# A change to a kernel

A Trainium2 kernel in raw Bass. Each change is traced through the code before it is run; then its result is given, and at the end why.

## The inputs

From the reference program:

~~~python
kernel_name = 'mk_decoder_postln_d1_seqx_r4_506d6e'
~~~

The reference program's inputs, by name, type and shape:

~~~text
x: float32 [32, 128, 256]
ctx_1024: float32 [32, 128, 256]
L0_attn_W_xproj: float32 [96, 256]
L0_attn_W_dt: float32 [256, 64]
L0_attn_b_dt: float32 [256]
L0_attn_A_log: float32 [256, 16]
L0_xattn_Wq: float32 [256, 256]
L0_xattn_Wk: float32 [256, 256]
L0_xattn_Wv: float32 [256, 256]
L0_xattn_Wo: float32 [256, 256]
L0_xattn_ln_gamma: float32 [256]
L0_xattn_ln_beta: float32 [256]
L0_ffn_Wg: float32 [256, 8]
L0_ffn_W1: float32 [8, 256, 1024]
L0_ffn_b1: float32 [8, 1024]
L0_ffn_W2: float32 [8, 1024, 256]
L0_ffn_b2: float32 [8, 256]
~~~

## The kernel

This version passes the check below. Parts that the changes do not touch are left out, as marked.

~~~python
from contextlib import ExitStack
import numpy as np
import concourse.bass as bass
from concourse import mybir
F32 = mybir.dt.float32
BF16 = mybir.dt.bfloat16
F32R = mybir.dt.float32r
I32 = mybir.dt.int32
ALU = mybir.AluOpType
ACT = mybir.ActivationFunctionType
AX = mybir.AxisListType
ds = bass.ds
P = 128
BATCH, SEQ, D = 32, 128, 256
T = BATCH * SEQ
KH = D // P
NT = T // P
NS, R = 16, 64
HEADS, DK = 16, 16
EXPERTS, FF = 8, 1024
TOPK = min(max(int(T * 2 / EXPERTS), 1), T)
EPS = 1e-5
ROW = D + EXPERTS
GB = 4
GT = GB * SEQ
GROUPS = T // GT
# ... lines 27 to 33 stand in the diff
    dve.tensor_tensor(part[:, 0, :], even, odd, ALU.add)
    dve.tensor_tensor(part[:, 1, :], even, odd, ALU.subtract)
    dve.tensor_tensor(part[:, 2, :], stats[:, :, 2], stats[:, :, 5], ALU.add).then_inc(done, 1)
    dve.wait_ge(done, 3 * before + 1)
    dve.tensor_scalar(mean[:], part[:, 0, :], 0.5, None, ALU.mult)
    dve.scalar_tensor_tensor(part[:, 3, :], part[:, 1, :], 0.25, part[:, 1, :], ALU.mult, ALU.mult).then_inc(done, 1)
    dve.wait_ge(done, 3 * before + 2)
    dve.scalar_tensor_tensor(var[:], part[:, 2, :], 1.0 / D, part[:, 3, :], ALU.mult, ALU.add).then_inc(done, 1)
class Scope:
    def __init__(self, nc, ctx, tag):
        self.nc, self.ctx, self.tag = nc, ctx, tag
        self.sems = []
    def sb(self, name, shape, dt=F32):
        return self.ctx.enter_context(self.nc.sbuf_tensor(f"{self.tag}_{name}", shape, dt))
    def ps(self, name, shape, dt=F32):
        return self.ctx.enter_context(self.nc.psum_tensor(f"{self.tag}_{name}_ps", shape, dt))
    def sem(self, name):
        self.sems.append(self.ctx.enter_context(self.nc.semaphore(f"{self.tag}_{name}")))
        return self.sems[-1]
def scan_phase(nc, x1, ident, xT_dram, w_proj_dram, w_bc_dram, w_dt_dram, b_dt_dram, a_log_dram, bc_dram, attention):
    with ExitStack() as ctx:
        s = Scope(nc, ctx, "scan")
        w_proj = s.sb("w_proj", [P, KH, R])
        w_bc = s.sb("w_bc", [P, KH, 2 * NS])
        w_dt = s.sb("w_dt", [R, D])
        b_dt = s.sb("b_dt", [P, KH])
        a_log = s.sb("a_log", [P, KH, NS])
        a_exp = s.sb("a_exp", [P, KH, NS])
        a_neg = s.sb("a_neg", [P, KH, NS])
        xT = [s.sb(f"xT{i}", [P, KH, GT]) for i in range(2)]
        rows = s.sb("rows", [2 * NS, GT])
        dt_low = s.sb("dt_low", [R, GT])
        z_abs = s.sb("z_abs", [P, KH, GT])
        z_exp = s.sb("z_exp", [P, KH, GT])
        z_log = s.sb("z_log", [P, KH, GT])
        z_pos = s.sb("z_pos", [P, KH, GT])
# ... lines 70 to 75 stand in the diff
        c_sb = s.sb("c_sb", [P, RING, GT])
        hc = s.sb("hc", [P, RING, KH, GT])
        yT = s.sb("yT", [P, KH, GT])
        stats = s.sb("stats", [P, GB, 6])
        moment = s.sb("moment", [P, GB, 2])
        shift = s.sb("shift", [P, GB])
        ln_var = s.sb("ln_var", [P, GB])
        rstd = s.sb("rstd", [P, GB])
        eps = s.sb("eps", [P, 1])
        dx_ps = [s.ps(f"dx{i}", [P, 512]) for i in range(KH)]
        drive_ps = [s.ps(f"drive{i}", [P, 512]) for i in range(KH)]
        y_ps = [s.ps(f"y{i}", [P, 512]) for i in range(KH)]
        m_ps = [s.ps(f"m{i}", [P, 512]) for i in range(2)]
        proj_loaded = s.sem("proj_loaded")
        const_loaded = s.sem("const_loaded")
        x_loaded = [s.sem(f"x_loaded{i}") for i in range(2)]
        zeroed = s.sem("zeroed")
        a_ready = s.sem("a_ready")
        proj_ready = s.sem("proj_ready")
        dt_copied = s.sem("dt_copied")
        rows_ready = s.sem("rows_ready")
        rows_stored = s.sem("rows_stored")
        b_loaded = [s.sem(f"b_loaded{i}") for i in range(RING)]
        c_loaded = [s.sem(f"c_loaded{i}") for i in range(RING)]
        z_ready = s.sem("z_ready")
        z_abs_ready = s.sem("z_abs_ready")
        z_exp_ready = s.sem("z_exp_ready")
        z_log_ready = s.sem("z_log_ready")
        z_pos_ready = s.sem("z_pos_ready")
        delta_ready = s.sem("delta_ready")
        dx_ready = s.sem("dx_ready")
        dx_copied = s.sem("dx_copied")
        decay_ready = s.sem("decay_ready")
# ... lines 109 to 114 stand in the diff
        y_started = s.sem("y_started")
        y_copied = s.sem("y_copied")
        turned = s.sem("turned")
        stats_ready = s.sem("stats_ready")
        stats_seen = s.sem("stats_seen")
        mv_ready = s.sem("mv_ready")
        shift_ready = s.sem("shift_ready")
        lv_ready = s.sem("lv_ready")
        rstd_ready = s.sem("rstd_ready")
        normed = s.sem("normed")
        consts = 4
# ... lines 126 to 134 stand in the diff
                sp.dma_start(w_proj[:], w_proj_dram).then_inc(proj_loaded, 16)
                sp.dma_start(w_bc[:], w_bc_dram).then_inc(proj_loaded, 16)
                sp.dma_start(xT[0][:], xT_dram[:, :, 0:GT]).then_inc(x_loaded[0], 16)
                sp.dma_start(w_dt[:], w_dt_dram).then_inc(const_loaded, 16)
                sp.dma_start(b_dt[:], b_dt_dram).then_inc(const_loaded, 16)
                sp.dma_start(a_log[:], a_log_dram).then_inc(const_loaded, 16)
                sp.dma_start(ident[0][:], ident[1]).then_inc(const_loaded, 16)
                def store_rows(i, par):
                    g = 2 * i + par
                    sp.wait_ge(rows_ready, g + 1)
# ... lines 145 to 154 stand in the diff
                            sp.wait_ge(drive_ready, dve_drives(back, m))
                    sp.dma_start(b_sb[:, n % RING, :], bc_dram[par, n:n + 1, :].broadcast_to([P, GT])).then_inc(b_loaded[n % RING], 16)
                def load_c(i, par, n):
                    g = 2 * i + par
                    if n == 0:
                        sp.wait_ge(rows_stored, 16 * (g + 1))
                    sp.wait_ge(hc_ready, STEPS * g + n + 1)
                    sp.dma_start(c_sb[:, n % RING, :], bc_dram[par, NS + n:NS + n + 1, :].broadcast_to([P, GT])
                                 ).then_inc(c_loaded[n % RING], 16)
                def group(i, par, fetch, final=False):
                    g = 2 * i + par
                    for n in range(STEPS):
                        if n == STEPS - RING - 1 and not final:
                            store_rows(i + par, 1 - par)
                        ahead = n + RING
                        if ahead < STEPS:
                            load_b(i, par, ahead)
                        elif not final:
                            load_b(i + par, 1 - par, ahead - STEPS)
                        ahead = n + RING - 1
                        if ahead < STEPS:
                            load_c(i, par, ahead)
                        elif not final:
                            load_c(i + par, 1 - par, ahead - STEPS)
                        if n == STEPS - 2 and fetch:
                            sp.wait_ge(y_started, g + 1)
                            sp.wait_ge(dx_ready, g + 1)
                            sp.dma_start(xT[par][:], xT_dram[:, :, ds((g + 2) * GT, GT)]).then_inc(x_loaded[par], 16)
                store_rows(0, 0)
                for n in range(RING):
                    load_b(0, 0, n, first=True)
                sp.dma_start(xT[1][:], xT_dram[:, :, GT:2 * GT]).then_inc(x_loaded[1], 16)
                for n in range(RING - 1):
                    load_c(0, 0, n)
                attention.load(sp)
                with sp.Fori(0, GROUPS // 2 - 1) as i:
                    group(i, 0, True)
                    group(i, 1, True)
                group(GROUPS // 2 - 1, 0, False)
                group(GROUPS // 2 - 1, 1, False, final=True)
            @block.tensor
            def _(pe):
                def project(i, par, first=False):
                    g = 2 * i + par
                    pe.wait_ge(x_loaded[par], 16 * (i + 1))
                    if not first:
                        pe.wait_ge(normed, g + 1)
                    for k in range(KH):
                        pe.matmul(m_ps[1][0:2 * NS, :], w_bc[:, k, :], xT[par][:, k, :], start=(k == 0), stop=(k == KH - 1))
                    for k in range(KH):
                        last = pe.matmul(m_ps[0][0:R, :], w_proj[:, k, :], xT[par][:, k, :], start=(k == 0), stop=(k == KH - 1))
                    last.then_inc(proj_ready, 1)
                def step_size(g):
                    pe.wait_ge(dt_copied, g + 1)
                    pe.wait_ge(rows_ready, g + 1)
                    for k in range(KH):
                        last = pe.matmul(m_ps[k][:], w_dt[:, k * P:(k + 1) * P], dt_low[:], start=True, stop=True)
                    last.then_inc(z_ready, 1)
                def add_state(q, n):
                    pe.wait_ge(hc_ready, q + 1 + RING)
                    for k in range(KH):
                        last = pe.matmul(y_ps[k][:], ident[0][:], hc[:, n % RING, k, :], start=False, stop=(n == NS - 1))
                    last.then_inc(hc_summed, 1)
                def start_y(i, par):
                    g = 2 * i + par
                    pe.wait_ge(y_copied, g + 1)
# ... lines 221 to 228 stand in the diff
                        for k in range(KH):
                            c = (j % 2) * D + k * P
                            last = pe.transpose(m_ps[j // 2][:, c:c + P], yT[:, k, j * P:(j + 1) * P], ident[0][:])
                    last.then_inc(turned, 1)
                def group(i, par, final=False):
                    g = 2 * i + par
                    for n in range(STEPS):
                        if n == LAG:
                            start_y(i, par)
                        add_state(STEPS * g + n - LAG, (n - LAG) % STEPS)
                        if n == LAG + 1:
                            turn(g)
                        if not final:
                            if n == 7:
# ... lines 243 to 255 stand in the diff
                group(GROUPS // 2 - 1, 0)
                group(GROUPS // 2 - 1, 1, final=True)
                for n in range(NS - LAG, NS):
                    add_state(STEPS * (GROUPS - 1) + n, n)
                turn_last = GROUPS
                pe.wait_ge(y_copied, turn_last + 1)
                for j in range(GB):
                    for k in range(KH):
                        c = (j % 2) * D + k * P
                        last = pe.transpose(m_ps[j // 2][:, c:c + P], yT[:, k, j * P:(j + 1) * P], ident[0][:])
                last.then_inc(turned, 1)
            @block.scalar
            def _(act):
                nc.scalar.preload_act_table_set("natural_log_exp_and_others")
                def copy_rows(g, first=False):
                    act.wait_ge(proj_ready, g + 1)
                    if not first:
                        act.wait_ge(rows_stored, 16 * g)
                    act.activation(rows[:], m_ps[1][0:2 * NS, :], ACT.Copy).then_inc(rows_ready, 1)
                def copy_low(g):
                    act.activation(dt_low[:], m_ps[0][0:R, :], ACT.Copy).then_inc(dt_copied, 1)
                def softplus_parts(g, first=False):
                    act.wait_ge(z_ready, g + 1)
                    if not first:
                        act.wait_ge(z_log_ready, g)
                        act.wait_ge(delta_ready, g)
                    for k in range(KH):
                        act.activation(z_abs[:, k, :], m_ps[k][:], ACT.Abs, bias=b_dt[:, k:k + 1]).then_inc(z_abs_ready, 1)
                        act.activation(z_pos[:, k, :], m_ps[k][:], ACT.Relu, bias=b_dt[:, k:k + 1]).then_inc(z_pos_ready, 1)
                def softplus_exp(g):
                    act.wait_ge(z_abs_ready, 2 * (g + 1))
                    act.activation(z_exp[:], z_abs[:], ACT.Exp, scale=-1.0).then_inc(z_exp_ready, 1)
                def softplus_log(g, first=False):
                    act.wait_ge(z_exp_ready, g + 1)
                    if not first:
                        act.wait_ge(delta_ready, g)
                    act.activation(z_log[:], z_exp[:], ACT.Ln, bias=1.0).then_inc(z_log_ready, 1)
                def copy_dx(i, par, first=False):
                    g = 2 * i + par
                    act.wait_ge(dx_ready, g + 1)
                    if not first:
                        act.wait_ge(drive_ready, dve_drives(g - 1, STEPS - 1))
                    for k in range(KH):
                        act.activation(dx_ps[k][:], dx[par][:, k, :], ACT.Copy).then_inc(dx_copied, 1)
                def decays(par, q, n):
                    act.wait_ge(scanned, KH * (q + 1))
                    for k in range(KH):
                        act.activation(decay[:, n % RING, k, :, 1:SEQ], delta[par][:, k, :, 1:SEQ], ACT.Exp,
                                       scale=a_neg[:, k, n:n + 1]).then_inc(decay_ready, 1)
                def copy_drive(g, n):
                    q = STEPS * g + n
                    act.wait_ge(drive_made, pool_drives(g, n))
# ... lines 308 to 313 stand in the diff
                    act.activation(yT[:, 0, :], y_ps[0][:], ACT.Copy)
                    act.activation(yT[:, 1, :], y_ps[1][:], ACT.Copy).then_inc(y_copied, 1)
                def inv_std(g):
                    act.wait_ge(mv_ready, g + 1)
                    act.wait_ge(normed, g + 1)
                    act.activation(ln_var[:], moment[:, :, 1], ACT.Ln, bias=eps[:, 0:1]).then_inc(lv_ready, 1)
                    act.wait_ge(lv_ready, g + 1)
                    act.activation(rstd[:], ln_var[:], ACT.Exp, scale=-0.5).then_inc(rstd_ready, 1)
                def normalise(g):
                    act.wait_ge(shift_ready, g + 1)
                    for j in range(GB):
                        last = act.activation(x1[:, ds(GB * g + j, 1), :].rearrange("p o d -> p (o d)"),
                                              m_ps[j // 2][:, (j % 2) * D:(j % 2 + 1) * D], ACT.Identity,
                                              bias=shift[:, j:j + 1], scale=rstd[:, j:j + 1])
                    last.then_inc(normed, 1)
                def group(i, par, final=False):
                    g = 2 * i + par
                    for n in range(STEPS):
                        q = STEPS * g + n
                        if n + 2 < STEPS:
                            decays(par, q + 2, n + 2)
                        elif not final:
                            if n + 2 == STEPS:
                                act.wait_ge(delta_ready, g + 2)
                            decays(1 - par, q + 2, n + 2 - STEPS)
                        if n + 1 in POOL_STEPS:
                            copy_drive(g, n + 1)
                        if n == LAG:
                            copy_y(g)
                        if n == LAG + 2:
                            inv_std(g)
                        if n == LAG + 3:
                            normalise(g)
                        if not final:
                            if n == 8:
                                copy_rows(g + 1)
                                copy_low(g + 1)
                            if n == 10:
                                softplus_parts(g + 1)
# ... lines 353 to 360 stand in the diff
                copy_low(0)
                act.wait_ge(const_loaded, 16 * consts)
                act.activation(a_exp[:], a_log[:], ACT.Exp).then_inc(a_ready, 1)
# ... lines 364 to 375 stand in the diff
                group(GROUPS // 2 - 1, 0)
                group(GROUPS // 2 - 1, 1, final=True)
                copy_y(GROUPS)
                inv_std(GROUPS)
                normalise(GROUPS)
            @block.vector
# ... lines 382 to 390 stand in the diff
                def scan(g, n):
                    q = STEPS * g + n
                    dve.wait_ge(hc_ready, q + 1)
# ... lines 394 to 399 stand in the diff
                        dve.tensor_tensor_scan(state[:, n % RING, k, :],
                                               decay[:, n % RING, k, :, :].rearrange("p b t -> p (b t)"),
                                               drive_ps[k][:], 0.0, ALU.mult, ALU.add).then_inc(scanned, 1)
                def statistics(g):
                    dve.wait_ge(turned, g + 2)
                    for j in range(GB):
                        last = dve.bn_stats(stats[:, j, :], m_ps[j // 2][:, (j % 2) * D:(j % 2 + 1) * D])
                    last.then_inc(stats_ready, 1)
                    dve.wait_ge(stats_ready, g + 1)
                    dve.wait_ge(shift_ready, g)
                    dve.sem_inc(stats_seen, 1)
                    for j in range(GB):
                        last = dve.bn_aggr(moment[:, j, :], stats[:, j, :])
                    last.then_inc(mv_ready, 1)
                def shifts(g):
                    dve.wait_ge(rstd_ready, g + 1)
                    dve.wait_ge(normed, g + 1)
# ... lines 417 to 423 stand in the diff
                            statistics(g)
                        if n == LAG + 3:
                            shifts(g)
# ... lines 427 to 432 stand in the diff
                    group(2 * i)
                    group(2 * i + 1)
                group(GROUPS - 2)
                group(GROUPS - 1, final=True)
                dve.wait_ge(const_loaded, 16 * consts)
                attention.prepare(dve, ident[0])
                statistics(GROUPS)
                shifts(GROUPS)
            @block.gpsimd
            def _(pool):
                def step_sizes(i, par, first=False):
                    g = 2 * i + par
                    pool.wait_ge(z_log_ready, g + 1)
                    pool.wait_ge(z_pos_ready, 2 * (g + 1))
                    if not first:
                        pool.wait_ge(decay_ready, KH * STEPS * (g - 1) + KH)
                    pool.tensor_tensor(delta[par][:].rearrange("p k b t -> p k (b t)"), z_log[:], z_pos[:], ALU.add).then_inc(delta_ready, 1)
                def step_inputs(i, par, first=False):
                    g = 2 * i + par
# ... lines 452 to 462 stand in the diff
                def outputs(g, n):
                    q = STEPS * g + n
                    pool.wait_ge(c_loaded[n % RING], slot_use(g, n))
                    pool.wait_ge(scanned, KH * (q + 1 + RING))
                    pool.wait_ge(hc_summed, q + 1)
                    pool.tensor_tensor(hc[:, n % RING, :, :], state[:, n % RING, :, :],
                                       c_sb[:, n % RING, :].unsqueeze(1).broadcast_to([P, KH, GT]), ALU.mult).then_inc(hc_ready, 1)
                def group(i, par, final=False):
                    g = 2 * i + par
                    for n in range(STEPS):
                        if n + 3 in POOL_STEPS:
                            make_drive(g, par, n + 3)
                        elif n + 3 - STEPS in POOL_STEPS and not final:
                            make_drive(g + 1, 1 - par, n + 3 - STEPS)
                        outputs(g, n)
                        if not final:
                            if n == 11:
                                step_sizes(i + par, 1 - par)
                            if n == 12:
                                step_inputs(i + par, 1 - par)
                pool.sem_inc(hc_summed, RING - LAG)
# ... lines 484 to 490 stand in the diff
                for n in POOL_STEPS:
                    if n < 3:
                        make_drive(0, 0, n)
                with pool.Fori(0, GROUPS // 2 - 1) as i:
                    group(i, 0)
                    group(i, 1)
                group(GROUPS // 2 - 1, 0)
                group(GROUPS // 2 - 1, 1, final=True)
        return s.sems
def products(pe, out, pairs, start, stop):
    for n, (a_hi, a_lo, b_hi, b_lo) in enumerate(pairs):
        pe.matmul(out, a_hi, b_hi, start=start and n == 0, stop=False, skip_group_check=True)
        pe.matmul(out, a_hi, b_lo, start=False, stop=False, skip_group_check=True)
        last = pe.matmul(out, a_lo, b_hi, start=False, stop=stop and n == len(pairs) - 1, skip_group_check=True)
    return last
class Seq:
    def __init__(self, pair, offset):
        self.pair, self.offset = pair, offset
        self.parity = offset % 2
        self.half = pair + offset // 2
        self.b = 2 * pair + offset
    def plus(self, n):
        return Seq(self.pair, self.offset + n)
def since(eng, sem, count):
    if not (isinstance(count, int) and count < 1):
        eng.wait_ge(sem, count)
def attention_phase(nc, x1, ident, gate_all, const, ctxT_dram, table_dram, acc_dram, choice, row, row_stored, finished):
    with ExitStack() as ctx:
        s = Scope(nc, ctx, "attn")
        (q_w_hi, q_w_lo), (kv_w_hi, kv_w_lo), (o_w_hi, o_w_lo) = const.w_parts
        w_g, norm, affine, pick, eps, ident_bf = const.w_g, const.norm, const.affine, const.pick, const.eps, const.ident_bf
        x1b = [s.sb(f"x1b{i}", [P, D]) for i in range(2)]
        x1T_hi = s.sb("x1T_hi", [P, KH, P], F32R)
        x1T_lo = s.sb("x1T_lo", [P, KH, P], F32R)
        ctxT = [s.sb(f"ctxT{i}", [P, KH, P]) for i in range(2)]
        ctx_hi = [s.sb(f"ctx_hi{i}", [P, KH, P], F32R) for i in range(2)]
        ctx_lo = [s.sb(f"ctx_lo{i}", [P, KH, P], F32R) for i in range(2)]
        q_stats = s.sb("q_stats", [P, 6])
        k_stats = s.sb("k_stats", [P, 6])
        qk_mv = s.sb("qk_mv", [P, 2, 2])
        qk_lnv = s.sb("qk_lnv", [P, 2])
        qk_rstd = s.sb("qk_rstd", [P, 2])
        qkn = s.sb("qkn", [P, 2, D])
        qT = [s.sb(f"qT{i}", [P, KH, 2, P]) for i in range(2)]
# ... lines 535 to 585 left out
        with nc.Block() as block:
# ... lines 587 to 604 left out
            def _(pool):
                def copy_x1(q):
                    since(pool, m["x1_turned"], q.b - 1)
                    pool.tensor_copy(x1b[q.parity][:], x1[:, ds(GB + q.b, 1), :].rearrange("p o d -> p (o d)")).then_inc(m["x1b_ready"], 1)
                def split_ctx(q):
                    pool.wait_ge(ctx_loaded[q.parity], 16 * (q.half + 1))
                    since(pool, m["kv_ready"], q.b - 1)
                    pool.sem_inc(m["ctx_seen"], 1)
# ... lines 613 to 615 left out
                def halve_q(q):
                    pool.wait_ge(m["qk_ready"], q.b + 1)
                    since(pool, m["s_ready"], 4 * q.b)
                    pool.sem_inc(m["qb_seen"], 1)
# ... lines 620 to 622 left out
                def round_k(q):
                    since(pool, m["st_ready"], 4 * (q.b - 1))
                    pool.sem_inc(m["k_seen"], 1)
# ... lines 626 to 634 left out
                def normalise(q):
                    pool.wait_ge(m["o_rstd_ready"], q.b + 1)
                    since(pool, row_stored[q.parity], 32 * q.half)
                    pool.sem_inc(m["o_rstd_seen"], 1)
                    pool.tensor_scalar(row[q.parity][:, 0:D], res[:], o_mv[:, 0:1], o_rstd[:, 0:1], ALU.subtract,
                                       ALU.mult).then_inc(m["x2_ready"], 1)
                def round_mix(q):
                    pool.wait_ge(m["mix_ready"], q.b + 1)
                    since(pool, m["o_ready"], q.b)
                    pool.sem_inc(m["mix_seen"], 1)
# ... lines 645 to 677 left out
            def _(pe):
                def turn_x1(q):
# ... lines 680 to 682 left out
                    for k in range(KH):
                        last = pe.transpose(turn_ps[:, k * P:(k + 1) * P], x1b[q.parity][:, k * P:(k + 1) * P], ident[:])
# ... lines 685 to 698 left out
                def turn_qk(q):
                    pe.wait_ge(m["qkn_ready"], q.b + 1)
                    for i in range(2):
                        for k in range(KH):
                            c = (i * KH + k) * P
                            last = pe.transpose(q_ps[:, c:c + P], qkn[:, i, k * P:(k + 1) * P], ident[:])
# ... lines 705 to 761 left out
                def turn_x2(q):
# ... lines 763 to 765 left out
                    for k in range(KH):
                        last = pe.transpose(turn_ps[:, (KH + k) * P:(KH + k + 1) * P], row[q.parity][:, k * P:(k + 1) * P], ident[:])
# ... lines 768 to 805 left out
            def _(act):
                nc.scalar.preload_act_table_set("natural_log_exp_and_others")
                def high_of_x1(q):
                    act.wait_ge(m["x1_turned"], q.b + 1)
                    since(act, m["q_ready"], q.b)
                    act.activation(x1T_hi[:].rearrange("p k t -> p (k t)"), turn_ps[:, 0:KH * P], ACT.Copy).then_inc(m["x1T_high"], 1)
                def inv_std_qk(q):
                    act.wait_ge(m["qk_moments"], q.b + 1)
                    act.activation(qk_lnv[:], qk_mv[:, :, 1], ACT.Ln, bias=eps[:, 0:1]).then_inc(m["qk_lnv_ready"], 1)
                    act.wait_ge(m["qk_lnv_ready"], q.b + 1)
                    since(act, m["qkn_ready"], q.b)
                    act.activation(qk_rstd[:], qk_lnv[:], ACT.Exp, scale=-0.5).then_inc(m["qk_rstd_ready"], 1)
                def copy_values(q):
                    act.wait_ge(m["qkn_ready"], q.b + 1)
                    since(act, m["pv_done"], q.b - 1)
                    act.activation(vz[q.parity][:, :, 0::3, :], kv_ps[:, D:2 * D].rearrange("p (h e d) -> p h e d", e=2, d=DK),
                                   ACT.Copy).then_inc(m["v_ready"], 1)
                def scale_qk(q):
                    act.wait_ge(m["qkn_turned"], q.b + 1)
                    since(act, m["qk_low"], 2 * (q.b - 1))
                    for k in range(KH):
                        for e in range(2):
                            act.activation(qT[q.parity][:, k, e, :], q_ps[:, k * P:(k + 1) * P], ACT.Identity,
                                           bias=affine[:, 1, e, k:k + 1], scale=affine[:, 0, e, k:k + 1])
                        c = (KH + k) * P
                        last = act.activation(kT[q.parity][:, k, :], q_ps[:, c:c + P], ACT.Identity,
                                              bias=norm[:, 1, k:k + 1], scale=norm[:, 0, k:k + 1])
                    last.then_inc(m["qk_ready"], 1)
                def copy_top(q):
                    act.wait_ge(m["top_turned"], q.b + 1)
                    since(act, m["st_ready"], 4 * q.b)
                    act.activation(topT[:], turn_ps[:, 0:P // 2].bitcast(BF16), ACT.Copy).then_inc(m["top_ready"], 1)
                def exps(q, j):
# ... lines 839 to 841 left out
                    act.activation(prob[q.parity][:, 4 * j:4 * j + 4, :].rearrange("p h q -> p (h q)"), s_ps[j][:], ACT.Exp,
                                   scale=DK ** -0.5).then_inc(m["exp_done"], 1)
                def inv_std_o(q):
                    act.wait_ge(m["o_moments"], q.b + 1)
                    act.activation(o_lnv[:], o_mv[:, 1:2], ACT.Ln, bias=eps[:, 0:1]).then_inc(m["o_lnv_ready"], 1)
                    act.wait_ge(m["o_lnv_ready"], q.b + 1)
                    since(act, m["x2_ready"], q.b)
                    act.activation(o_rstd[:], o_lnv[:], ACT.Exp, scale=-0.5).then_inc(m["o_rstd_ready"], 1)
                def copy_x2(q):
                    act.wait_ge(m["x2_turned"], q.b + 1)
                    since(act, m["g_ready"], q.b)
                    act.activation(x2T[:], turn_ps[:, KH * P:2 * KH * P], ACT.Copy).then_inc(m["x2T_ready"], 1)
                def gate_exp(q):
                    act.wait_ge(m["g_ready"], q.b + 1)
                    act.activation(g_exp[:], turn_ps[:, 0:EXPERTS], ACT.Exp, scale=-1.0).then_inc(m["g_exp_ready"], 1)
                    act.wait_ge(m["g_exp_ready"], q.b + 1)
                    since(act, m["gate_ready"], q.b)
                    act.activation(g_den[:], g_exp[:], ACT.Copy, bias=1.0).then_inc(m["g_den_ready"], 1)
# ... lines 860 to 882 left out
            def _(dve):
# ... lines 884 to 893 left out
                def moments(q):
                    dve.wait_ge(m["q_stats_ready"], q.b + 1)
                    dve.wait_ge(m["k_stats_ready"], q.b + 1)
                    dve.sem_inc(m["stats_seen"], 1)
# ... lines 898 to 917 left out
                def residual(q):
                    since(dve, m["x2_ready"], q.b)
                    dve.wait_ge(m["o_ready"], q.b + 1)
                    dve.tensor_tensor(res[:], o_ps[:, 0:D], x1[:, ds(GB + q.b, 1), :].rearrange("p o d -> p (o d)"),
                                      ALU.add).then_inc(m["res_ready"], 1)
                def moments_o(q):
# ... lines 924 to 926 left out
                    dve.sem_inc(m["o_stats_seen"], 1)
# ... lines 928 to 959 left out
class AttentionConstants:
# ... lines 961 to 980 left out
    def prepare(self, dve, ident):
# ... lines 982 to 988 left out
        dve.tensor_copy(self.ident_bf[:], ident[:]).then_inc(self.ready, 1)
# ... lines 990 to 998 left out
        self.before = s.sb("before", [P, P])
# ... lines 1000 to 1006 left out
class Weights:
# ... lines 1008 to 1027 left out
    def round(self, act, pair, parity, number):
        stage, hi, _, loaded, _ = self.piece(number, parity)
        act.wait_ge(loaded, 16 * (2 * pair + parity + 1))
        act.activation(hi, stage, ACT.Copy).then_inc(self.w_high, 1)
# ... lines 1032 to 1035 left out
class ExpertInput:
# ... lines 1037 to 1045 left out
    def take_list(self, pool, e, par):
        pool.tensor_copy(self.lst[par][:], self.lists[:, ds(e, 1), :].rearrange("p o s -> p (o s)")).then_inc(self.lst_ready, 1)
        pool.wait_ge(self.lst_ready, e + 1)
        pool.sem_inc(self.waited, 1)
# ... lines 1050 to 1054 left out
def choose_phase(nc, ident, gate_all, row_stored, lists_dram, table_dram, const, weights, inputs, w1_dram, w2_dram):
    CH = P // EXPERTS
    J = T // CH
# ... lines 1058 to 1062 left out
    with ExitStack() as ctx:
        s = Scope(nc, ctx, "choose")
        bits_i, bits_f, same, before, place = const.bits_i, const.bits_f, const.same, const.before, const.place
# ... lines 1066 to 1088 left out
        slot = s.sb("slot", [P, J])
# ... lines 1090 to 1129 left out
        with nc.Block() as block:
# ... lines 1131 to 1143 left out
            def _(pe):
                for par in range(2):
                    last = pe.transpose(gate_ps[:, par * P:(par + 1) * P], gate_all[:, par, :, :].rearrange("p e c -> p (e c)"), ident[:])
# ... lines 1147 to 1160 left out
                for h in range(2):
                    for par in range(2):
                        c = (2 * h + par) * P
                        last = pe.transpose(turn_ps[:, c:c + P], part_f[:, h, par * P:(par + 1) * P], ident[:])
# ... lines 1165 to 1191 left out
            def _(act):
                for number in range(2 * weights.PIECES):
                    weights.round(act, 0, 0, number)
                for b in range(BLOCKS):
                    act.wait_ge(lo_ready, b + 1)
                    act.activation(lo_val[:].rearrange("p (r m) a l -> p r m a l", r=2)[:, :, b * BLOCK:(b + 1) * BLOCK, 0, :],
                                   lo_hot[:].rearrange("p (r m) l -> p r m l", r=2)[:, :, b * BLOCK:(b + 1) * BLOCK, :],
                                   ACT.Copy, scale=place[:, 0:1]).then_inc(place_ready, 1)
            @block.vector
            def _(dve):
# ... lines 1202 to 1243 left out
                dve.scalar_tensor_tensor(slot[:], cum2[:], start2[:, 0:1], chosen[:], ALU.add, ALU.mult).then_inc(stage, 1)
                dve.wait_ge(stage, 10)
                dve.tensor_scalar(slot_i[:], slot[:], -1.0, None, ALU.add).then_inc(stage, 1)
# ... lines 1247 to 1285 left out
def expert_phase(nc, ident, weights, inputs, lists_dram, table_dram, acc_dram, w1_dram, b1_dram, w2_dram, b2_dram):
# ... lines 1287 to 1293 left out
    with ExitStack() as ctx:
# ... lines 1295 to 1343 left out
        with nc.Block() as block:
# ... lines 1345 to 1368 left out
            def _(pool):
# ... lines 1370 to 1379 left out
                def scatter(h):
                    for t in range(HS):
# ... lines 1382 to 1385 left out
                        pool.sem_inc(waited, 1)
# ... lines 1387 to 1407 left out
            def _(pe):
                def turn(h, k):
                    pe.wait_ge(gathered[h.parity][h.part], 16 * HS * (h.pair + 1))
                    since(pe, x_ready, KH * h.u + k - 1)
                    for t in range(HS):
                        last = pe.transpose(t_ps[k][:, t * P:(t + 1) * P], xg[h.parity][:, HS * h.part + t, k * P:(k + 1) * P], ident[:])
# ... lines 1414 to 1437 left out
                def half(h, before=True, after=True):
                    for f in range(FT):
# ... lines 1440 to 1442 left out
                        elif before:
# ... lines 1444 to 1454 left out
            def _(act):
                nc.scalar.preload_act_table_set("gelu_and_others")
                def gelu(h, f):
# ... lines 1458 to 1461 left out
                    act.activation(hid[:, f % 2, :], h_ps[f % 2][:], ACT.Gelu, bias=b1[h.parity][:, f:f + 1]).then_inc(gelu_done, 1)
                def round_hidden(h, f):
                    act.wait_ge(gelu_done, FT * h.u + f + 1)
                    since(act, hid_used, FT * h.u + f + 1 - RING_H)
                    act.activation(hid_hi[:, f % RING_H, :], hid[:, f % 2, :], ACT.Copy).then_inc(hid_high, 1)
# ... lines 1467 to 1476 left out
            def _(dve):
# ... lines 1478 to 1504 left out
                def half(h, before=True, after=True):
                    for f in range(FT):
# ... lines 1507 to 1513 left out
                        if after and f == 4:
                            if h.part == 1:
                                take_gates(h.plus(1))
                            elif not before:
# ... lines 1518 to 1525 left out
def final_phase(nc, acc_dram, out_dram):
# ... lines 1527 to 1529 left out
    with ExitStack() as ctx:
# ... lines 1531 to 1551 left out
        with nc.Block() as block:
# ... lines 1553 to 1584 left out
            def _(act):
                nc.scalar.preload_act_table_set("natural_log_exp_and_others")
                act.wait_ge(set_up, 1)
                def inv_std(c):
                    act.wait_ge(moments_ready, c + 1)
                    act.activation(lnv[:, c, :], moment[:, c, :, 1], ACT.Ln, bias=eps[:, 0:1]).then_inc(lnv_ready, 1)
                    act.wait_ge(lnv_ready, c + 1)
                    act.activation(rstd[:, c, :], lnv[:, c, :], ACT.Exp, scale=-0.5).then_inc(rstd_ready, 1)
                inv_std(0)
                for c in range(CHUNKS):
# ... lines 1595 to 1597 left out
                    for t in range(C - BY_POOL):
                        last = act.activation(o[:, c, t, :], a[:, c, t, :], ACT.Identity, bias=shift[:, c, t:t + 1], scale=rstd[:, c, t:t + 1])
# ... lines 1600 to 1607 left out
def build(nc, xT, w_proj, w_bc, w_dt, b_dt, a_log, ident_dram, ctxT, w_q, w_kv, w_o, w_g, norm, even_odd, pick,
# ... lines 1609 to 1611 left out
    rows = nc.dram_tensor("rows", (2, 2 * NS, GT), F32, kind="Internal").ap()
    lists = nc.dram_tensor("lists", (EXPERTS, TOPK), I32, kind="Internal").ap()
    with ExitStack() as ctx:
        s = Scope(nc, ctx, "all")
        ident = s.sb("ident", [P, P])
# ... lines 1617 to 1620 left out
        with ExitStack() as front:
            x1 = Scope(nc, front, "front").sb("x1", [P, GB + NT, D])
            attention = AttentionConstants(Scope(nc, front, "xattn"), w_q, w_kv, w_o, w_g, norm, even_odd, pick)
            scanned = scan_phase(nc, x1, (ident, ident_dram), xT, w_proj, w_bc, w_dt, b_dt, a_log, rows, attention)
            attention_phase(nc, x1, ident, gate_all, attention, ctxT, table, acc, choice, row, row_stored, scanned)
        with ExitStack() as back:
            weights = Weights(Scope(nc, back, "weights"))
            inputs = ExpertInput(Scope(nc, back, "input"))
            choose_phase(nc, ident, gate_all, row_stored, lists, table, choice, weights, inputs, w1, w2)
            expert_phase(nc, ident, weights, inputs, lists, table, acc, w1, b1, w2, b2)
        final_phase(nc, acc, out)
def kernel(x, ctx_1024, L0_attn_W_xproj, L0_attn_W_dt, L0_attn_b_dt, L0_attn_A_log, L0_xattn_Wq, L0_xattn_Wk,
# ... lines 1633 to 1654 left out
    arrays = {
        "xT": halves(x.reshape(T, D).T),
        "w_proj": halves(w_xproj[:R].T),
        "w_bc": halves(w_xproj[R:].T),
# ... lines 1659 to 1661 left out
        "ident": np.eye(P, dtype=np.float32),
# ... lines 1663 to 1687 left out
~~~

## The check

Each version is built for the chip and then run in the instruction-level simulator with its race detector on. The run must end, and the outputs must be finite and agree with the reference within bounds. A version can fail by a data race, a semaphore race, a deadlock, NaN or inf, wrong values, a read of memory that it has not written, or a refusal by the build. The simulator fills memory that was never written with NaN and refuses most reads of bytes that still belong to an earlier tile.

## Change 1, to the kernel above

~~~diff
--- before.py
+++ after.py
@@ -27,7 +27,9 @@
 RING = 4
 STEPS = NS
 LAG = 3
-POOL_STEPS = (2, 6, 10, 14)
+POOL_STEPS = (6, 13)
+TURN_STEPS = (3, 5, 8, 10)
+DVE_STEPS = tuple(n for n in range(NS) if n not in POOL_STEPS + TURN_STEPS)
 def merge_moments(dve, stats, stats_ready, stats_count, part, mean, var, done, before):
     even, odd = stats[:, :, 1], stats[:, :, 4]
     dve.wait_ge(stats_ready, stats_count)
@@ -70,6 +72,10 @@
         delta = [s.sb(f"delta{i}", [P, KH, GB, SEQ]) for i in range(2)]
         dx = [s.sb(f"dx{i}", [P, KH, GT]) for i in range(2)]
         drive = s.sb("drive", [P, KH, GT])
+        dxT = s.sb("dxT", [P, GB, D])
+        bT = [s.sb(f"bT{i}", [P, GB, NS]) for i in range(2)]
+        weighed = [s.sb(f"weighed{i}", [P, GB, D]) for i in range(2)]
+        none = s.sb("none", [P, 1])
         decay = s.sb("decay", [P, RING, KH, GB, SEQ])
         state = s.sb("state", [P, RING, KH, GT])
         b_sb = s.sb("b_sb", [P, RING, GT])
@@ -109,6 +115,12 @@
         drive_ready = s.sem("drive_ready")
         drive_made = s.sem("drive_made")
         drive_copied = s.sem("drive_copied")
+        bT_made = s.sem("bT_made")
+        bT_copied = s.sem("bT_copied")
+        dx_turned = s.sem("dx_turned")
+        dxT_copied = s.sem("dxT_copied")
+        weighed_ready = s.sem("weighed_ready")
+        drive_turned = s.sem("drive_turned")
         scanned = s.sem("scanned")
         hc_ready = s.sem("hc_ready")
         hc_summed = s.sem("hc_summed")
@@ -126,9 +138,15 @@
         def pool_drives(g, n):
             return len(POOL_STEPS) * g + len([x for x in POOL_STEPS if x <= n])
         def dve_drives(g, n):
-            return KH * ((STEPS - len(POOL_STEPS)) * g + len([x for x in range(n + 1) if x not in POOL_STEPS]))
+            return KH * (len(DVE_STEPS) * g + len([x for x in DVE_STEPS if x <= n]))
+        def turned_drives(g, n):
+            return len(TURN_STEPS) * g + len([x for x in TURN_STEPS if x <= n])
         def slot_use(g, n):
             return 16 * (STEPS // RING * g + n // RING + 1)
+        def b_users(n):
+            return [x for x in range(STEPS) if x not in TURN_STEPS and x % RING == n % RING]
+        def b_use(g, n):
+            return 16 * (len(b_users(n)) * g + b_users(n).index(n) + 1)
         with nc.Block() as block:
             @block.sync
             def _(sp):
@@ -145,10 +163,14 @@
                     sp.dma_start(bc_dram[par], rows[:]).then_inc(rows_stored, 16)
                 def load_b(i, par, n, first=False):
                     g = 2 * i + par
+                    if n in TURN_STEPS:
+                        return
                     if n == 0:
                         sp.wait_ge(rows_stored, 16 * (g + 1))
+                    users = b_users(n)
                     if not first:
-                        back, m = (g, n - RING) if n >= RING else (g - 1, n - RING + STEPS)
+                        at = users.index(n)
+                        back, m = (g, users[at - 1]) if at else (g - 1, users[-1])
                         if m in POOL_STEPS:
                             sp.wait_ge(drive_made, pool_drives(back, m))
                         else:
@@ -221,8 +243,36 @@
                     for k in range(KH):
                         last = pe.matmul(y_ps[k][:], ident[0][:], xT[par][:, k, :], start=True, stop=False)
                     last.then_inc(y_started, 1)
+                def weights_of_b(i, par):
+                    g = 2 * i + par
+                    pe.wait_ge(z_abs_ready, 2 * (g + 1))
+                    pe.wait_ge(z_pos_ready, 2 * (g + 1))
+                    for j in range(GB):
+                        for k in range(KH):
+                            last = pe.matmul(m_ps[0][:, j * NS:(j + 1) * NS], xT[par][:, k, j * P:(j + 1) * P], w_bc[:, k, 0:NS],
+                                             start=(k == 0), stop=(k == KH - 1))
+                    last.then_inc(bT_made, 1)
+                def turn_dx(i, par):
+                    g = 2 * i + par
+                    pe.wait_ge(dx_ready, g + 1)
+                    pe.wait_ge(bT_copied, g + 1)
+                    for j in range(GB):
+                        for k in range(KH):
+                            c = (j % 2) * D + k * P
+                            last = pe.transpose(m_ps[j // 2][:, c:c + P], dx[par][:, k, j * P:(j + 1) * P], ident[0][:])
+                    last.then_inc(dx_turned, 1)
+                def turn_drive(g, par, n):
+                    q = STEPS * g + n
+                    slot = (len(TURN_STEPS) * par + TURN_STEPS.index(n)) % 2
+                    pe.wait_ge(weighed_ready, turned_drives(g, n))
+                    for k in range(KH):
+                        pe.wait_ge(scanned, KH * (q + RING - 1) + k + 1)
+                        for j in range(GB):
+                            last = pe.transpose(drive_ps[k][:, j * P:(j + 1) * P], weighed[slot][:, j, k * P:(k + 1) * P], ident[0][:])
+                        last.then_inc(drive_turned, 1)
                 def turn(g):
                     pe.wait_ge(y_copied, g + 1)
+                    pe.wait_ge(dxT_copied, g + 1)
                     pe.wait_ge(z_abs_ready, 2 * (g + 1))
                     pe.wait_ge(z_pos_ready, 2 * (g + 1))
                     for j in range(GB):
@@ -243,13 +293,21 @@
                                 project(i + par, 1 - par)
                             if n == 9:
                                 step_size(g + 1)
+                            if n == 11:
+                                weights_of_b(i + par, 1 - par)
+                            if n == 15:
+                                turn_dx(i + par, 1 - par)
+                        if n + 1 in TURN_STEPS:
+                            turn_drive(g, par, n + 1)
                 pe.wait_ge(proj_loaded, 16 * 2)
                 project(0, 0, first=True)
                 pe.wait_ge(const_loaded, 16 * consts)
                 step_size(0)
-                pe.wait_ge(zeroed, 3)
+                weights_of_b(0, 0)
+                pe.wait_ge(zeroed, 4)
                 for k in range(KH):
                     pe.matmul(y_ps[k][:], ident[0][:], hc[:, RING - 1, k, :], start=True, stop=False)
+                turn_dx(0, 0)
                 with pe.Fori(0, GROUPS // 2 - 1) as i:
                     group(i, 0)
                     group(i, 1)
@@ -308,6 +366,24 @@
                     for k in range(KH):
                         act.wait_ge(scanned, KH * (q + RING - 1) + k + 1)
                         act.activation(drive_ps[k][:], drive[:, k, :], ACT.Copy).then_inc(drive_copied, 1)
+                def copy_b(g, par):
+                    act.wait_ge(bT_made, g + 1)
+                    act.activation(bT[par][:].rearrange("p j n -> p (j n)"), m_ps[0][:, 0:GB * NS], ACT.Copy).then_inc(bT_copied, 1)
+                def copy_turned(g):
+                    act.wait_ge(dx_turned, g + 1)
+                    for h in range(2):
+                        last = act.activation(dxT[:, 2 * h:2 * h + 2, :].rearrange("p j d -> p (j d)"), m_ps[h][:], ACT.Copy)
+                    last.then_inc(dxT_copied, 1)
+                def weigh_drive(g, par, n):
+                    slot = (len(TURN_STEPS) * par + TURN_STEPS.index(n)) % 2
+                    act.wait_ge(drive_turned, KH * turned_drives(g, n))
+                    if n == TURN_STEPS[0]:
+                        act.wait_ge(dxT_copied, g + 1)
+                        act.wait_ge(bT_copied, g + 1)
+                    for j in range(GB):
+                        last = act.activation(weighed[slot][:, j, :], dxT[:, j, :], ACT.Identity, bias=none[:, 0:1],
+                                              scale=bT[par][:, j, n:n + 1])
+                    last.then_inc(weighed_ready, 1)
                 def copy_y(g):
                     act.wait_ge(hc_summed, STEPS * g + RING)
                     act.wait_ge(turned, g)
@@ -353,8 +429,14 @@
                                 softplus_exp(g + 1)
                             if n == 11:
                                 softplus_log(g + 1)
+                            if n == 12:
+                                copy_b(g + 1, 1 - par)
                             if n == 15:
                                 copy_dx(i + par, 1 - par)
+                            if n == 15:
+                                copy_turned(g + 1)
+                        if n + 2 in TURN_STEPS:
+                            weigh_drive(g, par, n + 2)
                 act.sem_inc(turned, 1)
                 act.sem_inc(normed, 1)
                 copy_rows(0, first=True)
@@ -364,12 +446,15 @@
                 softplus_parts(0, first=True)
                 softplus_exp(0)
                 softplus_log(0, first=True)
+                copy_b(0, 0)
                 act.wait_ge(a_ready, 2)
-                act.wait_ge(zeroed, 3)
+                act.wait_ge(zeroed, 4)
                 act.wait_ge(delta_ready, 1)
                 for n in range(2):
                     decays(0, n, n)
                 copy_dx(0, 0, first=True)
+                copy_turned(0)
+                act.sem_inc(drive_turned, KH * 2)
                 with act.Fori(0, GROUPS // 2 - 1) as i:
                     group(i, 0)
                     group(i, 1)
@@ -382,9 +467,9 @@
             def _(dve):
                 def drives(g, n):
                     q = STEPS * g + n
-                    dve.wait_ge(b_loaded[n % RING], slot_use(g, n))
-                    for k in range(KH):
-                        if n == 0:
+                    dve.wait_ge(b_loaded[n % RING], b_use(g, n))
+                    for k in range(KH):
+                        if n == DVE_STEPS[0]:
                             dve.wait_ge(dx_copied, KH * g + k + 1)
                         dve.wait_ge(scanned, KH * (q + RING - 1) + k + 1)
                         dve.tensor_tensor(drive_ps[k][:], dx_ps[k][:], b_sb[:, n % RING, :], ALU.mult).then_inc(drive_ready, 1)
@@ -394,6 +479,8 @@
                     for k in range(KH):
                         if n in POOL_STEPS:
                             dve.wait_ge(drive_copied, KH * pool_drives(g, n) + k + 1)
+                        elif n in TURN_STEPS:
+                            dve.wait_ge(drive_turned, KH * (turned_drives(g, n) - 1 + 2) + k + 1)
                         else:
                             dve.wait_ge(drive_ready, dve_drives(g, n) - KH + k + 1)
                         dve.wait_ge(decay_ready, KH * (q + 1) + k + 1)
@@ -417,7 +504,7 @@
                     dve.scalar_tensor_tensor(shift[:], moment[:, :, 0], -1.0, rstd[:], ALU.mult, ALU.mult).then_inc(shift_ready, 1)
                 def group(g, final=False):
                     for n in range(STEPS):
-                        if n not in POOL_STEPS:
+                        if n in DVE_STEPS:
                             drives(g, n)
                         scan(g, n)
                         if n == LAG + 2:
@@ -427,6 +514,7 @@
                 dve.sem_inc(scanned, KH * RING)
                 dve.memset(decay[:].rearrange("p r k b t -> p (r k b) t")[:, :, 0], 0.0).then_inc(zeroed, 1)
                 dve.memset(eps[:], EPS).then_inc(zeroed, 1)
+                dve.memset(none[:], 0.0).then_inc(zeroed, 1)
                 dve.wait_ge(a_ready, 1)
                 dve.tensor_scalar(a_neg[:], a_exp[:], -1.0, None, ALU.mult).then_inc(a_ready, 1)
                 with dve.Fori(0, GROUPS // 2 - 1) as i:
@@ -452,11 +540,12 @@
                     pool.wait_ge(delta_ready, g + 1)
                     if not first:
                         pool.wait_ge(dx_copied, KH * g)
+                        pool.wait_ge(dx_turned, g)
                     pool.tensor_tensor(dx[par][:], delta[par][:].rearrange("p k b t -> p k (b t)"), xT[par][:], ALU.mult).then_inc(dx_ready, 1)
                 def make_drive(g, par, n):
                     if n == POOL_STEPS[0]:
                         pool.wait_ge(dx_ready, g + 1)
-                    pool.wait_ge(b_loaded[n % RING], slot_use(g, n))
+                    pool.wait_ge(b_loaded[n % RING], b_use(g, n))
                     pool.wait_ge(drive_copied, KH * pool_drives(g, n))
                     pool.tensor_tensor(drive[:], dx[par][:], b_sb[:, n % RING, :].unsqueeze(1).broadcast_to([P, KH, GT]),
                                        ALU.mult).then_inc(drive_made, 1)
@@ -484,7 +573,7 @@
                 pool.sem_inc(decay_ready, 2)
                 pool.sem_inc(drive_copied, KH)
                 pool.memset(hc[:, RING - LAG:RING, :, :], 0.0).then_inc(zeroed, 1)
-                pool.wait_ge(zeroed, 3)
+                pool.wait_ge(zeroed, 4)
                 pool.sem_inc(hc_ready, RING)
                 step_sizes(0, 0, first=True)
                 step_inputs(0, 0, first=True)
~~~

### Trace

1. The hunks in order.
   - Constants: POOL_STEPS becomes (6, 13) and TURN_STEPS is (3, 5, 8, 10). DVE_STEPS is 0, 1, 2, 4, 7, 9, 11, 12, 14, 15.
   - SBUF: dxT, bT[2], weighed[2], none. Six semaphores.
   - Counting helpers: dve_drives, turned_drives, b_users, b_use.
   - SP: load_b skips turn steps and waits for the previous real user of the slot.
   - PE: weights_of_b and turn_dx in the m_ps banks, turn_drive in the drive_ps banks, one more wait in turn, calls at n=11, n=15 and n+1 in TURN_STEPS, zeroed 4.
   - ACT: copy_b, copy_turned, weigh_drive, their calls, and drive_turned preset by 4.
   - DVE: b_use, a scan branch, memset of none.
   - Pool: dx_turned wait, b_use, zeroed 4.

2. Space and legality. Growth per partition is 4096 + 512 + 8192 + 4 bytes, near 12.8 KB. The printed scan buffers and x1 come to about 158,000 bytes, giving about 171,000. The constants' sizes are left out, so no total can be formed. No PSUM is added; the eight banks stay. ACT reads and writes fp32 PSUM, PE writes PSUM, Pool gains no PSUM operand.

3. Does the b ring still count correctly? Slot users: slot 0 has 0, 4, 12; slot 1 has 1, 9, 13; slot 2 has 2, 6, 14; slot 3 has 7, 11, 15. Each has three, so b_use is 16·(3g + index + 1). The prologue loads 0, 1, 2 and returns for 3. In group 0, SP step 3 loads 7 with at=0, so back=-1, m=15 and the wait is KH·(10·(-1)+10) = 0, already met. Step 7 loads 11 and waits for drive 7. Step 13 loads the next group's 1 and waits for pool step 13, `drive_made`. Every reload follows the reader of that slot, and each reader waited for its load, so two loads of one slot are never in flight. Closed by `back, m = (g, users[at - 1]) if at else (g - 1, users[-1])`.

4. Is bc_dram overwritten too early? store_rows at step 11 of g rewrites the half that g-1 read. SP has by then waited for g-1's users 12, 13, 14 (loads 0, 1, 2) and 15 (load 7 at step 3). The last C loads are consumed by outputs that load_c's hc_ready waits count. Closed.

5. Bank m_ps between groups. step_size(g+1) at PE n=9 fills both banks; softplus_parts reads them at ACT n=10. weights_of_b at n=11 waits `z_abs_ready, 2 * (g + 1)` and the matching z_pos_ready, so both reads have ended. For each j the start matmul clears the bank's bits and the k=1 matmul adds to the same 16 columns before the next j starts. The Trainium skill's PSUM page says a first_mm clears bits, not data, so finished columns survive. copy_b waits bT_made. turn_dx waits bT_copied. copy_turned waits dx_turned. turn(g) at n=4 waits `dxT_copied, g + 1`. project at n=7 still waits normed. No bank overlap remains.

6. Shapes and values. weights_of_b gives [128 tokens, 16] from xT as stationary and the first 16 columns of w_bc, which are B. turn_dx places (j, k) at column (j%2)·256 + k·128, so m_ps[h] is exactly dxT[:, 2h:2h+2, :]. weighed is dxT times the per-token bT[:, j, n]; transposing block (j, k) back to drive_ps[k][:, j·128:] yields dx·B with channels on partitions, matching the DVE product.

7. drive_turned arithmetic. ACT adds 4 first. For the t-th turned drive PE brings it to 4 + 2(t-1) + k + 1. scan waits KH·(t-1+2)+k+1, the same. weigh_drive waits 2t, which is 4 + 2(t-2): the turn two back has finished, so the weighed slot is free. Four turns per group keep slot alternation even across groups. Can PE increment before the preset? It first needs weighed_ready, issued by ACT after the preset. Closed.

8. drive_ps. turn_drive waits `scanned, KH * (q + RING - 1) + k + 1`; scanned starts at 8, so that is scan q-1, half k. DVE's next drive and ACT's copy_drive wait on the later scan, which itself waited for drive_turned. PE in bank 0 while DVE scans k=1 touches different banks.

9. Buffer reuse. bT and dxT are read by weigh_drive. copy_turned(g+1) rewrites dxT after dx_turned, which PE raises after turn_drive(10), which waited for the last weighed_ready; so the reads have ended. bT alternates over two groups. dx[par] is rewritten by step_inputs only after `dx_turned, g`, though g-1 would do. xT[par] is refetched after y_started(g+1); the skill's TensorE page says matmuls complete in program order, so the earlier weights_of_b read is over. `none` is written before the fourth zeroed increment, which ACT awaits.

10. Deadlock, middle group. ACT issues weigh 3, 5, 8, 10 at n=1, 3, 6, 8; PE turns them at the end of n=2, 4, 7, 9.
    - Around 5: ACT n=3 does copy_y, needing only PE n=2's add_state. PE n=4 does turn, then turn_drive(5). DVE scan 5 follows, then statistics; ACT n=5 needs scan 5 for copy_drive(6) before inv_std. No cycle.
    - Around 8: ACT n=6 normalise needs shifts after scan 6, whose drive was copied at ACT n=5. Then weigh 8. PE n=7 project needs that normed, then turn_drive(8) needs scan 7, whose decay came at ACT n=5.
    - Around 10: ACT n=8 copies rows and low after project, then weighs 10 (needing turn 5). PE n=9 step_size needs copy_low, then turns 10.
    - End: ACT n=12 copy_drive(13) needs scan 12, then copy_b needs PE n=11. ACT n=15 copy_dx, then copy_turned needs PE n=15, which needs output 12, bT_copied, and dx_ready from Pool n=12. Pool's make_drive(13) at n=10 needs load 13 at SP step 9, which needs drive 9 and output 7.

11. Prologue and last group. PE: project, step_size, weights_of_b(0) after softplus_parts(0), zeroed 4, turn_dx(0) after Pool's step_inputs(0). ACT reaches copy_b before its a_ready wait, and copy_turned(0) after copy_dx. DVE's three zeroed increments precede its a_ready wait; Pool supplies the fourth. In the final group the new preparation calls sit under `if not final`, while weigh_drive and turn_drive still run for its own four steps.

12. Forecast. The riskiest access is PE writing drive_ps in place of DVE, closed by the scanned wait before it and the drive_turned wait in scan. The other exposures are the unseen SBUF total and the `g - 1` intermediate of -1 in step 3, whose final value is 0. No printed line breaks an order or a count, so the version is expected to pass.

Verdict before the run: it passes the check (chance of passing: 80 in 100).

### Result

The version passed the check.

## Why change 1 passed

A near version failed with a data race:

~~~text
RaceCondition: Single-core race (core 0)
READ(scan_dxT) without proper synchronization with prior op WRITE(scan_dxT) which is Activation instruction #17, but this READ is only synchronized with Activation instructions through #10.
Prior Instruction I-1302 : ACT Activation wait:S[scan_dx_turned]>=1 out=[dt.float32@scan_dxT_set:[[1024, 128], [1, 512]]] in=[dt.float32@scan_m0_ps_set:[[512, 128], [1, 512]], 0, 1, 0] func=ActivationFunctionType.Copy 
[cut]
~~~

From that version to this one:

~~~diff
--- before.py
+++ after.py
@@ -166,5 +166,5 @@
                     if n in TURN_STEPS:
                         return
-                    if n < RING:
+                    if n == 0:
                         sp.wait_ge(rows_stored, 16 * (g + 1))
                     users = b_users(n)
@@ -262,7 +262,7 @@
                             last = pe.transpose(m_ps[j // 2][:, c:c + P], dx[par][:, k, j * P:(j + 1) * P], ident[0][:])
                     last.then_inc(dx_turned, 1)
-                def turn_drive(g, n):
+                def turn_drive(g, par, n):
                     q = STEPS * g + n
-                    slot = TURN_STEPS.index(n) % 2 if len(TURN_STEPS) % 2 == 0 else None
+                    slot = (len(TURN_STEPS) * par + TURN_STEPS.index(n)) % 2
                     pe.wait_ge(weighed_ready, turned_drives(g, n))
                     for k in range(KH):
@@ -299,5 +299,5 @@
                                 turn_dx(i + par, 1 - par)
                         if n + 1 in TURN_STEPS:
-                            turn_drive(g, n + 1)
+                            turn_drive(g, par, n + 1)
                 pe.wait_ge(proj_loaded, 16 * 2)
                 project(0, 0, first=True)
@@ -376,6 +376,9 @@
                     last.then_inc(dxT_copied, 1)
                 def weigh_drive(g, par, n):
-                    slot = TURN_STEPS.index(n) % 2 if len(TURN_STEPS) % 2 == 0 else None
-                    act.wait_ge(drive_turned, KH * (turned_drives(g, n) - 2) + KH * 2)
+                    slot = (len(TURN_STEPS) * par + TURN_STEPS.index(n)) % 2
+                    act.wait_ge(drive_turned, KH * turned_drives(g, n))
+                    if n == TURN_STEPS[0]:
+                        act.wait_ge(dxT_copied, g + 1)
+                        act.wait_ge(bT_copied, g + 1)
                     for j in range(GB):
                         last = act.activation(weighed[slot][:, j, :], dxT[:, j, :], ACT.Identity, bias=none[:, 0:1],
~~~

The easiest place to break was a read-after-write on one engine. `copy_turned` writes `dxT` on ACT, and `weigh_drive`, later on the same queue, reads it as `dxT[:, j, :]`. Issue order does not make that write visible.

The line that keeps it right is `act.wait_ge(dxT_copied, g + 1)`, under `if n == TURN_STEPS[0]`. `last.then_inc(dxT_copied, 1)` sits on the second of the two copies. For g = 0 the count is 1, so the first weighing waits for that copy to complete. Steps 5, 8 and 10 follow on the same queue behind that wait.

The near version lacked this wait. It waited only on `drive_turned`, which the preset of `KH * 2` = 4 satisfies for the first two weighings. Its message names I-1302, waiting on `scan_dx_turned` >= 1 and writing from `scan_m0_ps`: that is `copy_turned(0)` with h = 0. The reader is not named, but `dxT` is new in this change and `weigh_drive` is its only reader, so the read is a weighing. The read was ordered with Activation instructions only through #10, and the write is #17.

The deciding rule comes from the message and the code together: a same-engine read needs synchronisation with the earlier write. The Trainium skill's VectorE page agrees for consecutive instructions: it measured stale same-engine reads when no semaphore stands between, a ScalarE accumulator case included, and for DVE it says that one intervening op also removes them. Here other ACT instructions stand between the copy and the weighing. This pair on a chip is not run.

The trace in hindsight. No step tests the deciding risk. Step 9 asks only whether `dxT` is rewritten too early ("so the reads have ended"); the read after `copy_turned` on the same ACT queue, and the line `act.wait_ge(dxT_copied, g + 1)`, are never weighed. Step 12 names `drive_ps` as the riskiest access instead. The pass was forecast from mostly true but incomplete reasons.

Step 10 is false in "needing only PE n=2's add_state": `copy_y` also has `act.wait_ge(turned, g)`. With the preset of 1, that is met by turn(g-2), so no cycle follows.

Step 2 left the SBUF total open because the constants' sizes are left out; the pass settles that it fits. The pass also settles that the -1 group index of step 3 builds and gives a wait already met.

To carry over. When a change adds a buffer that one ACT helper writes and a later ACT helper reads, check for a wait that covers the writer's completion, or an explicit drain, before the first read, as well as the waits that guard rewriting.
